# Routing mask rebuilt: own and rival logits in one 128-row product, rotated expert rows, a smaller judge matrix with its threshold folded in

A Trainium2 kernel in raw Bass, reviewed for correctness before it was run.

## The reference

~~~python
import numpy as np
import jax
import jax.numpy as jnp
def _softmax(x, axis=-1):
    return jax.nn.softmax(x, axis=axis)
def _gelu(x):
    return jax.nn.gelu(x, approximate=True)
def _silu(x):
    return jax.nn.silu(x)
def _sigmoid(x):
    return jax.nn.sigmoid(x)
def _layernorm(x, axis=-1, eps=1e-05):
    m = jnp.mean(x, axis=axis, keepdims=True)
    v = jnp.var(x, axis=axis, keepdims=True)
    return (x - m) / jnp.sqrt(v + eps)
def _scatter_add(tgt, idx, src, axis=0):
    return tgt.at[idx].add(src)
def _segment_sum(src, seg, n):
    return jax.ops.segment_sum(src, seg, n)
kernel_name = 'mk_adaln_ffn_d1_seqx_r2_2e9d1d'
def setup_inputs(seed: int=0):
    np.random.seed(seed)
    _w = jnp.asarray
    def _rec_inputs():
        import jax
        import jax.numpy as jnp
        _rk = jax.random.key(seed)
        x = -0.000125 + 0.9999 * jax.random.normal(jax.random.fold_in(_rk, 1), (8, 512, 2048), jnp.float32)
        _lenS = 512 - jax.random.randint(jax.random.fold_in(_rk, 7), (8,), 0, max(1, 512 // 4) + 1, jnp.int32)
        _lenS2 = 512 - jax.random.randint(jax.random.fold_in(_rk, 8), (8,), 0, max(1, 512 // 4) + 1, jnp.int32)
        itok_B_0_23 = jax.random.randint(jax.random.fold_in(_rk, 11), (8,), 0, 24, jnp.int32)
        return (x, itok_B_0_23)
    x, itok_B_0_23 = _rec_inputs()
    def _L0_cond_setup():
        import jax, jax.numpy as jnp
        import numpy as np
        R = 16
        ALPHA = 32
        SCALING = ALPHA / R
        SLOTS = 32
        IN_F = 2048
        OUT_F = 2048
        B, T = (8, 512)
        key = jax.random.key(seed)
        k1, k2, k3, k4, k5, k6 = jax.random.split(key, 6)
        x = jax.random.normal(k1, (B, T, IN_F), dtype=jnp.float32)
        adapter_mapping = jax.random.randint(k2, (B,), 0, SLOTS, dtype=jnp.int32)
        W = jax.random.normal(k3, (OUT_F, IN_F), dtype=jnp.float32) * 0.02
        b = jax.random.normal(k4, (OUT_F,), dtype=jnp.float32) * 0.02
        lora_As = jax.random.normal(k5, (SLOTS, IN_F, R), dtype=jnp.float32) * 0.02
        lora_Bs = jax.random.normal(k6, (SLOTS, R, OUT_F), dtype=jnp.float32) * 0.02
        return {'x': x, 'adapter_mapping': adapter_mapping, 'W': W, 'b': b, 'lora_As': lora_As, 'lora_Bs': lora_Bs}
    _L0_cond_all = _L0_cond_setup()
    _L0_cond_in = {k: v for k, v in _L0_cond_all.items() if k in ('W', 'b', 'lora_As', 'lora_Bs')}
    del _L0_cond_all
    def _L0_ffn_setup():
        import jax, jax.numpy as jnp
        import numpy as np
        R = 16
        LORA_ALPHA = 16
        SCALING = LORA_ALPHA / R
        key = jax.random.key(seed)
        kx, kr, ka = jax.random.split(key, 3)
        B, S, D, DO, E = (4, 1024, 2048, 2048, 8)
        x = jax.random.normal(kx, (B, S, D), dtype=jnp.float32)
        bound_r = 1.0 / np.sqrt(D)
        route_w = jax.random.uniform(kr, (E, D), jnp.float32, -bound_r, bound_r)
        bound_a = 1.0 / np.sqrt(D)
        A = jax.random.uniform(ka, (E, R, D), jnp.float32, -bound_a, bound_a)
        kb = jax.random.fold_in(key, 7)
        Bw = jax.random.normal(kb, (E, DO, R), dtype=jnp.float32) * 0.02
        return {'x': x, 'route_w': route_w, 'A': A, 'Bw': Bw}
    _L0_ffn_all = _L0_ffn_setup()
    _L0_ffn_in = {k: v for k, v in _L0_ffn_all.items() if k in ('route_w', 'A', 'Bw')}
    del _L0_ffn_all
    return {'x': x, 'itok_B_0_23': itok_B_0_23, 'L0_cond_W': _L0_cond_in['W'], 'L0_cond_b': _L0_cond_in['b'], 'L0_cond_lora_As': _L0_cond_in['lora_As'], 'L0_cond_lora_Bs': _L0_cond_in['lora_Bs'], 'L0_ffn_route_w': _L0_ffn_in['route_w'], 'L0_ffn_A': _L0_ffn_in['A'], 'L0_ffn_Bw': _L0_ffn_in['Bw']}
def reference(x, itok_B_0_23, L0_cond_W, L0_cond_b, L0_cond_lora_As, L0_cond_lora_Bs, L0_ffn_route_w, L0_ffn_A, L0_ffn_Bw):
    import jax
    import jax.numpy as jnp
    def _L0_cond_ref(x, adapter_mapping, W, b, lora_As, lora_Bs):
        import jax, jax.numpy as jnp
        import numpy as np
        R = 16
        ALPHA = 32
        SCALING = ALPHA / R
        SLOTS = 32
        IN_F = 2048
        OUT_F = 2048
        B, T = (8, 512)
        base_out = jnp.einsum('bti,oi->bto', x, W) + b
        A = lora_As[adapter_mapping]
        Bm = lora_Bs[adapter_mapping]
        lora_h = jnp.einsum('bti,bir->btr', x, A)
        lora_out = jnp.einsum('btr,bro->bto', lora_h, Bm)
        return base_out + lora_out * SCALING
    def _L0_ffn_ref(x, route_w, A, Bw):
        import jax, jax.numpy as jnp
        import numpy as np
        R = 16
        LORA_ALPHA = 16
        SCALING = LORA_ALPHA / R
        logits = jnp.einsum('bsd,ed->bse', x, route_w)
        topk_v, topk_idx = jax.lax.top_k(logits, 1)
        E = logits.shape[-1]
        route_weight = jax.nn.one_hot(topk_idx[..., 0], E, dtype=logits.dtype) * topk_v
        h = jnp.einsum('bsd,erd->bser', x, A)
        wh = route_weight[..., None] * h
        out = jnp.einsum('bser,eor->bso', wh, Bw) * SCALING
        return out
    x = x + _L0_ffn_ref(_L0_cond_ref(x, itok_B_0_23, L0_cond_W, L0_cond_b, L0_cond_lora_As, L0_cond_lora_Bs), L0_ffn_route_w, L0_ffn_A, L0_ffn_Bw)
    return x
_drawn_inputs = setup_inputs
def setup_inputs(seed=0):
    import zlib
    import numpy as np
    out = dict(_drawn_inputs(seed))
    spreads = {}
    factors = {'L0_cond_b': 8.0, 'L0_cond_lora_As': 4.418, 'L0_cond_lora_Bs': 4.377}
    for name, (base, spread) in spreads.items():
        noise = np.random.default_rng([zlib.crc32(name.encode()), seed]).standard_normal(out[name].shape)
        drawn = base * np.exp(spread * noise) if base else spread * noise
        out[name] = jnp.asarray(drawn.astype(out[name].dtype))
    for name, factor in factors.items():
        out[name] = (out[name] * factor).astype(out[name].dtype)
    return out
~~~

## The kernel before

This version passed the check below.

~~~python
from contextlib import ExitStack
import concourse.bass as bass
from concourse import mybir
ALU = mybir.AluOpType
ACT = mybir.ActivationFunctionType
AX_X = mybir.AxisListType.X
F32 = mybir.dt.float32
F32R = mybir.dt.float32r
I32 = mybir.dt.int32
P = 128
GROUP = 32
NGROUPS = P // GROUP
def adaln_ffn(nc, xT, slot_of, W, PT, bias, loraA, loraB, BwT, outT):
    NB, NQ, _, PC, T = xT.shape
    C = NQ * PC
    NP2 = C // 2
    NWB, NWH, _, WO, WI = W.shape
    E = 8
    R = 16
    ER = E * R
    PN = ER + E
    SCALING = 32 / R
    NSLOTS = loraA.shape[0]
    BIAS_ROW = E + R
    STACK = 3 * GROUP
    XRING = 12
    WRING = 8
    SRING = 4
    NWP = NWB * NWH
    PT_PARTS = [(0, 2), (2, 4), (4, 8), (8, 12), (12, 16)]
    NPT = len(PT_PARTS)
    OPEN = NWB // 2
    ORDER = [(blk, part) for part in range(NWH) for blk in range(OPEN)] + [
        (blk, part) for blk in range(OPEN, NWB) for part in range(NWH)]
    DONE = [max(n for n in range(NWP) if ORDER[n][0] == blk) + 1 for blk in range(NWB)]
    NPIECES = NB * NQ
    assert ER == P and WI == 2 * P and NWB == NP2 and NB * R == P and BIAS_ROW < GROUP
    ctx = ExitStack()
    with ctx:
        def sb(name, shape, dt=F32, scope=ctx):
            return scope.enter_context(nc.sbuf_tensor(name, shape, dt))
        def psum(name, shape):
            return ctx.enter_context(nc.psum_tensor(name, shape, F32))
        def sem(name):
            return ctx.enter_context(nc.semaphore(name))
        phase1 = ExitStack()
        w_ring = sb("w_ring", [P, WRING, WO, WI], F32, phase1)
        phase1.close()
        x_hi = sb("x_hi", [P, SRING, 2, T], F32R)
        x_lo = sb("x_lo", [P, SRING, 2, T], F32R)
        assert WRING == 2 * SRING and WO * WI == 2 * T
        x_ring = sb("x_ring", [P, XRING, PC, T])
        lb = x_ring[:, 8, :, :].rearrange("p c t -> p (c t)").rearrange("p (b c r) -> p b c r", b=NB, c=C)
        bw_raw = x_ring[:, 9, :, :].rearrange("p c t -> p (c t)")
        lb_cols = x_ring[:, 11, :, :].rearrange("p c t -> p (c t)").rearrange("p (c b r) -> p c b r", b=NB, c=C)
        EARLY = (8, 9, 11)
        phase1 = ExitStack()
        pt = sb("pt", [P, C, PN], F32, phase1)
        g_a = sb("g_a", [GROUP, NB, PN], F32, phase1)
        bp = sb("bp", [P, PN], F32, phase1)
        pb = sb("pb", [1, PN], F32, phase1)
        warm = sb("warm", [P, T], mybir.dt.bfloat16, phase1)
        ones = sb("ones", [P, 1], F32, phase1)
        beats0 = sb("beats0", [P, E, R], F32, phase1)
        phase1.close()
        e_top = sb("e_top", [2 * GROUP, T])
        e_two = sb("e_two", [2 * GROUP, T])
        e_odd = sb("e_odd", [GROUP, T])
        e_sum = sb("e_sum", [GROUP, T])
        wh_hi = [sb(f"wh_hi{i}", [P, T], F32R) for i in range(2)]
        wh_lo = [sb(f"wh_lo{i}", [P, T], F32R) for i in range(2)]
        wh = sb("wh", [P, T])
        assert C * PN + NB * PN + 2 * PN + P + 1 + T // 2 <= 9 * T, "the second lot covers the first"
        pb_sum = [sb(f"pb_sum{i}", [P, PN]) for i in range(2)]
        bias_sb = sb("bias_sb", [P, C])
        m_hi = sb("m_hi", [P, C, ER], F32R)
        m_lo = sb("m_lo", [P, C, ER], F32R)
        ext = [sb(f"ext{i}", [P, C, GROUP]) for i in range(2)]
        la = sb("la", [P, NB, C, R])
        bw_hi = sb("bw_hi", [P, C * P], F32R)
        bw_lo = sb("bw_lo", [P, C * P], F32R)
        g_st = sb("g_st", [STACK, NB, 3, ER], F32R)
        g_h, g_own, g_rival = g_a[:, :, E:PN], g_a[:, :, 0:E].unsqueeze(3).broadcast_to([GROUP, NB, E, R]), (
            g_a[:, :, 0:E].unsqueeze(2).broadcast_to([GROUP, NB, R, E]))
        G_PARTS = ((0, g_h, lambda ap: ap), (1, g_own, lambda ap: ap.rearrange("p b (e r) -> p b e r", e=E)),
                   (2, g_rival, lambda ap: ap.rearrange("p b (r e) -> p b r e", e=E)))
        e_bias = sb("e_bias", [2 * GROUP, 1])
        e_st = sb("e_st", [STACK, T], F32R)
        slots = sb("slots", [1, NB], I32)
        beats = sb("beats", [P, ER], F32R)
        all_beaten = sb("all_beaten", [P, 1])
        ahead = sb("ahead", [P, T], F32R)
        bank_e = psum("bank_e", [P, T])
        bank_h = psum("bank_h", [P, T])
        bank_r = psum("bank_r", [P, T])
        bank_l = psum("bank_l", [P, T])
        bank_out = [psum(f"bank_out{i}", [P, 2, T]) for i in range(2)]
        d_slots, d_bias, d_bw, d_lb, d_la0, d_la = (sem(n) for n in ("d_slots", "d_bias", "d_bw", "d_lb", "d_la0", "d_la"))
        d_pt = [sem(f"d_pt{i}") for i in range(NPT)]
        d_w_first = sem("d_w_first")
        d_w = [sem(f"d_w{i}") for i in range(WRING)]
        d_x = [sem(f"d_x{i}") for i in range(XRING)]
        d_out = [sem(f"d_out{i}") for i in range(XRING)]
        d_last = sem("d_last")
        d_g = sem("d_g")
        g_zero, g_const, g_lb, g_ext = sem("g_zero"), sem("g_const"), sem("g_lb"), sem("g_ext")
        t_pb, t_bp, t_w = (sem(n) for n in ("t_pb", "t_bp", "t_w"))
        t_ext, t_main, t_log, t_rival, t_stack, t_count, t_out = (
            sem(n) for n in ("t_ext", "t_main", "t_log", "t_rival", "t_stack", "t_count", "t_out"))
        a_beats, a_bp, a_ghi, a_bw, a_m = (sem(n) for n in ("a_beats", "a_bp", "a_ghi", "a_bw", "a_m"))
        a_xhi, a_top, a_odd, a_ehi, a_log, a_wh = (sem(n) for n in ("a_xhi", "a_top", "a_odd", "a_ehi", "a_log", "a_wh"))
        v_warm, v_pb, v_glo, v_bw, v_m, v_xlo, v_two, v_sum, v_elo, v_ahead, v_w, v_wh, v_whlo, v_out = (
            sem(n) for n in ("v_warm", "v_pb", "v_glo", "v_bw", "v_m", "v_xlo", "v_two", "v_sum", "v_elo", "v_ahead", "v_w", "v_wh", "v_whlo", "v_out"))
        UNITS = [(b, 0, T) for b in range(NB - 1)] + [(NB - 1, t, T // 2) for t in (0, T // 2)]
        NU = len(UNITS)
        HELD = [2] * (NU - 1) + [3]
        def x_landed(eng, k):
            eng.wait_ge(d_x[k % XRING], 16 * (k // XRING + 1))
        def x_pair(u, j):
            b, t0, nt = UNITS[u]
            k = NQ * b + 2 * j // PC
            return x_ring[:, k % XRING, 2 * j % PC:2 * j % PC + 2, t0:t0 + nt]
        WARM_UP = 6
        BW_AT = 19
        BP_AT = 20
        EHI_AT, ELO_AT = 1, 1
        LOG_AT, COPY_AT, AHEAD_AT, COUNT_AT, W_AT = 3, 4, 5, 6, 7
        CONSTS = 1 + (2 + E - 1) + 1 + (E - 1) + 1
        def w_banks(blk):
            if blk == 2:
                return [(bank_e, 4, 1), (bank_h, 5, 1)]
            if blk == 3:
                return [(bank_r, 6, 1), (bank_l, 7, 1)]
            return [(bank_out[blk % 2], 2 * blk, 2)]
        M_LOTS = [sum(len(w_banks(b)) for b in range(blk + 1)) for blk in range(NWB)]
        def out_banks(u, j):
            nt = UNITS[u][2]
            if nt == T:
                return bank_out[j % 2][:, :, :]
            return bank_out[j // 2 % 2][:, j % 2, :].rearrange("p (i t) -> p i t", i=2)
        def pairs_added(u, j):
            if UNITS[u][2] == T:
                return NP2 * u + j - 1
            if UNITS[u - 1][2] == T and j < 4:
                return NP2 * u - 1 + j // 2
            return NP2 * u + j - 3
        block = ctx.enter_context(nc.Block())
        @block.sync
        def _(sp):
            def load_w(n):
                if n >= WRING:
                    sp.wait_ge(t_w, n - WRING + 1)
                blk, part = ORDER[n]
                if n == 0:
                    sp.dma_start(w_ring[:, 0, 0:WO // 2, :], W[blk, part, :, 0:WO // 2, :]).then_inc(d_w_first, 16)
                    sp.dma_start(w_ring[:, 0, WO // 2:WO, :], W[blk, part, :, WO // 2:WO, :]).then_inc(d_w[0], 16)
                else:
                    sp.dma_start(w_ring[:, n % WRING, :, :], W[blk, part]).then_inc(d_w[n % WRING], 16)
            def load_x(k):
                slot = k % XRING
                if k >= XRING:
                    sp.wait_ge(d_out[slot], 16 * (k // XRING))
                elif slot in EARLY:
                    sp.wait_ge(t_bp, 1)
                    sp.wait_ge(v_bw, 1)
                sp.dma_start(x_ring[:, slot, :, :], xT[k // NQ, k % NQ]).then_inc(d_x[slot], 16)
            def store(k):
                sp.wait_ge(v_out, (k + 1) * (PC // 2))
                sp.dma_start(outT[k // NQ, k % NQ], x_ring[:, k % XRING, :, :]).then_inc(d_out[k % XRING], 16)
            for n in range(NWP):
                load_w(n)
                if n in (1, 3, 5):
                    k = 2 + n // 2
                    c0, c1 = PT_PARTS[k]
                    sp.dma_start(pt[:, c0:c1, :], PT[:, c0:c1, :]).then_inc(d_pt[k], 16)
                if n == 7:
                    sp.dma_start(bias_sb[:, :], bias).then_inc(d_bias, 16)
                if n == BW_AT:
                    sp.dma_start(bw_raw, BwT).then_inc(d_bw, 16)
                if n >= NWP - 4 * NQ and n % 4 == 3:
                    load_x((n - NWP + 4 * NQ) // 4)
            for k in range(NQ, XRING):
                load_x(k)
            LAG = 2
            LAST = NPIECES - NQ
            for k in range(LAST):
                store(k)
                if k >= LAG and k - LAG + XRING < NPIECES:
                    load_x(k - LAG + XRING)
            for u in range(NB - 1, NU):
                b, t0, nt = UNITS[u]
                for j in range(NP2):
                    sp.wait_ge(v_out, NP2 * u + j + 1)
                    q, c = 2 * j // PC, 2 * j % PC
                    sp.dma_start(outT[b, q, :, c:c + 2, t0:t0 + nt], x_pair(u, j)).then_inc(d_last, 16)
            for s in range(XRING):
                sp.wait_ge(d_out[s], 16 * len(range(s, LAST, XRING)))
            sp.wait_ge(d_last, 16 * NP2 * (NU - NB + 1))
        @block.gpsimd
        def _(pool):
            zeroed = (e_bias[:, :], g_a[:, :, :], ext[0][:, :, :], ext[1][:, :, :])
            for t in zeroed:
                pool.memset(t, 0.0).then_inc(g_zero, 1)
            pool.memset(ones[:, :], 1.0).then_inc(g_const, 1)
            pool.memset(beats0[:, :, :], 1.0).then_inc(g_zero, 1)
            pool.memset(all_beaten[:, :], -0.5).then_inc(g_zero, 1)
            pool.wait_ge(g_zero, len(zeroed) + 2)
            def select(ap, keep, value, base, pattern, channel=1):
                pool.affine_select(out=ap, in_=ap, compare_op=keep, fill=value, base=base,
                                   pattern=pattern, channel_multiplier=channel).then_inc(g_const, 1)
            select(e_bias[:, :], ALU.not_equal, 1.0, -BIAS_ROW, [[0, 1]])
            select(g_a[:, :, 0:E], ALU.not_equal, 1.0, 0, [[0, NB], [-1, E]])
            select(beats0[:, :, :], ALU.is_ge, 0.0, 0, [[-R, E], [0, R]])
            pool.wait_ge(g_const, 4)
            select(beats0[:, :, :], ALU.is_ge, 0.0, -1, [[R + 1, E], [0, R]], -1)
            for e in range(1, E):
                pool.wait_ge(g_const, 4 + e)
                select(beats0[:, 0:e, :], ALU.not_equal, -1.0, -R * e, [[-1, e], [0, R]])
            for e in range(1, E):
                if e >= 2:
                    pool.wait_ge(g_const, 4 + E + e - 1)
                select(all_beaten[:, :], ALU.is_ge, e - 0.5, R * e - 1, [[0, 1]], -1)
            pool.wait_ge(d_lb, 16 * NB)
            pool.tensor_copy(lb_cols, lb.rearrange("p b c r -> p c b r")).then_inc(g_lb, 1)
            def load_ext(u):
                if u == 2:
                    pool.wait_ge(d_la, 16 * (NB - 2))
                if u >= 2:
                    pool.wait_ge(t_ext, u - 1)
                pool.tensor_copy(ext[u % 2][:, :, E:E + R], la[:, UNITS[u][0], :, :]).then_inc(g_ext, 1)
            pool.wait_ge(d_la0, 16 * 2)
            for u in range(NU):
                load_ext(u)
        @block.scalar
        def _(act):
            for k in range(2):
                c0, c1 = PT_PARTS[k]
                act.dma_start(pt[:, c0:c1, :], PT[:, c0:c1, :]).then_inc(d_pt[k], 16)
            act.dma_start(slots[:, :], slot_of).then_inc(d_slots, 16)
            act.wait_ge(d_slots, 16)
            slot = [act.value_load(slots[0:1, b:b + 1], min_val=0, max_val=NSLOTS - 1) for b in range(NB)]
            def load_a(b0, b1):
                for b in range(b0, b1):
                    act.dma_start(la[:, b, :, :].rearrange("p c r -> p (c r)"),
                                  loraA[bass.ds(slot[b], 1), :, :].rearrange("s p n -> p (s n)")).then_inc(
                                      d_la0 if b < 2 else d_la, 16)
            def copy(out, in_, done):
                act.activation(out, in_, ACT.Copy).then_inc(done, 1)
            def m_block(n):
                act.wait_ge(t_w, DONE[n])
                for bank, c, k in w_banks(n):
                    sums = bank[:, :, 0:PN] if k == 2 else bank[:, 0:PN].unsqueeze(1)
                    copy(m_hi[:, c:c + k, :], sums[:, :, E:PN], a_m)
                    for i in range(2):
                        copy(ext[i][:, c:c + k, 0:E], sums[:, :, 0:E], a_m)
            def split_hi(u, j):
                b, _, nt = UNITS[u]
                g = NP2 * u + j
                if u == 0 and j < SRING:
                    act.wait_ge(t_w, NWP - WRING + j + 1)
                elif g >= SRING:
                    act.wait_ge(t_main, g - SRING + 1)
                x_landed(act, NQ * b + 2 * j // PC)
                copy(x_hi[:, g % SRING, :, 0:nt], x_pair(u, j), a_xhi)
            act.wait_ge(g_const, CONSTS)
            copy(beats[:, :], beats0[:, :, :].rearrange("p e r -> p (e r)"), a_beats)
            for n in range(NWB):
                if n == 0:
                    act.wait_ge(t_w, 2)
                    for b in range(NB):
                        act.dma_start(lb[:, b, :, :].rearrange("p c r -> p (c r)"),
                                      loraB[bass.ds(slot[b], 1), :, :].rearrange("s p n -> p (s n)")).then_inc(d_lb, 16)
                    load_a(0, 2)
                if n == BP_AT // NWH:
                    act.wait_ge(t_bp, 1)
                    act.activation(bp[:, :], bank_l[:, 0:PN], ACT.Copy, scale=float(SCALING)).then_inc(a_bp, 1)
                    act.wait_ge(t_pb, 1)
                    copy(pb[:, :], bank_r[0:1, 0:PN], a_bp)
                    act.wait_ge(a_bp, 2)
                    for b in range(NB):
                        act.dma_start(g_a[E:E + R, b, :], bp[b * R:(b + 1) * R, :]).then_inc(d_g, 16)
                    act.dma_start(g_a[BIAS_ROW:BIAS_ROW + 1, :, :], pb[:, :].unsqueeze(1).broadcast_to([1, NB, PN])).then_inc(d_g, 16)
                    load_a(2, NB)
                if n == NWB - 2:
                    act.wait_ge(d_g, 16 * (NB + 1))
                    for k, part, form in G_PARTS:
                        for i in range(2):
                            copy(form(g_st[i * GROUP:(i + 1) * GROUP, :, k, :]), part, a_ghi)
                if n == NWB - 3:
                    act.wait_ge(d_bw, 16)
                    copy(bw_hi[:, :], bw_raw, a_bw)
                if n == NWB - 1:
                    for j in range(SRING):
                        split_hi(0, j)
                m_block(n)
            for u, (b, _, nt) in enumerate(UNITS):
                act.wait_ge(t_ext, u + 1)
                if u >= 1:
                    act.wait_ge(v_two, u)
                act.activation(e_top[:, 0:nt], bank_e[2 * GROUP:4 * GROUP, 0:nt], ACT.Identity,
                               bias=e_bias[:, 0:1]).then_inc(a_top, 1)
                for j in range(NP2):
                    if j == 0:
                        act.wait_ge(v_two, u + 1)
                        if u >= 1:
                            act.wait_ge(v_sum, u)
                        copy(e_odd[:, 0:nt], e_two[GROUP:2 * GROUP, 0:nt], a_odd)
                    if j == EHI_AT:
                        act.wait_ge(v_sum, u + 1)
                        if u >= 1:
                            act.wait_ge(t_stack, u)
                        copy(e_st[0:GROUP, 0:nt], e_sum[:, 0:nt], a_ehi)
                        copy(e_st[2 * GROUP:3 * GROUP, 0:nt], e_sum[:, 0:nt], a_ehi)
                    if j == COPY_AT:
                        act.wait_ge(t_log, u + 1)
                        if u >= 1:
                            act.wait_ge(v_whlo, u)
                        copy(wh[:, 0:nt], bank_l[:, 0:nt], a_log)
                    if j < SRING:
                        split_hi(u, SRING + j)
                    elif u + 1 < NU:
                        split_hi(u + 1, j - SRING)
                act.wait_ge(v_wh, u + 1)
                if u >= 2:
                    act.wait_ge(t_out, NP2 * (u - 1))
                copy(wh_hi[u % 2][:, 0:nt], wh[:, 0:nt], a_wh)
        @block.vector
        def _(dve):
            def sub(out, a, b, done):
                dve.tensor_tensor(out, a, b, ALU.subtract).then_inc(done, 1)
            def m_block(n):
                for i, (bank, c, k) in enumerate(w_banks(n)):
                    sums = bank[:, :, 0:PN] if k == 2 else bank[:, 0:PN].unsqueeze(1)
                    dve.wait_ge(a_m, 3 * (M_LOTS[n] - len(w_banks(n)) + i + 1))
                    sub(m_lo[:, c:c + k, :], sums[:, :, E:PN], m_hi[:, c:c + k, :], v_m)
            def split_lo(u, j):
                nt = UNITS[u][2]
                g = NP2 * u + j
                if u == 0 and j < SRING:
                    dve.wait_ge(t_w, NWP - SRING + j + 1)
                elif g >= SRING:
                    dve.wait_ge(t_main, g - SRING + 1)
                dve.wait_ge(a_xhi, g + 1)
                sub(x_lo[:, g % SRING, :, 0:nt], x_pair(u, j), x_hi[:, g % SRING, :, 0:nt], v_xlo)
            dve.memset(warm[:, :], 0.0).then_inc(v_warm, 1)
            dve.wait_ge(d_bias, 16)
            for c in range(C):
                for k in range(NPT):
                    if c == PT_PARTS[k][0]:
                        dve.wait_ge(d_pt[k], 16)
                if c == 0:
                    dve.tensor_scalar(pb_sum[0][:, :], pt[:, 0, :], bias_sb[:, 0:1], None, ALU.mult).then_inc(v_pb, 1)
                else:
                    dve.wait_ge(v_pb, c)
                    dve.scalar_tensor_tensor(out=pb_sum[c % 2][:, :], in0=pt[:, c, :], scalar=bias_sb[:, c:c + 1],
                                             in1=pb_sum[(c - 1) % 2][:, :], op0=ALU.mult, op1=ALU.add).then_inc(v_pb, 1)
            for n in range(NWB):
                if n == NWB - 2:
                    for k, part, form in G_PARTS:
                        dve.wait_ge(a_ghi, 2 * k + 1)
                        sub(form(g_st[2 * GROUP:3 * GROUP, :, k, :]), part, form(g_st[0:GROUP, :, k, :]), v_glo)
                if n == NWB - 3:
                    dve.wait_ge(a_bw, 1)
                    sub(bw_lo[:, :], bw_raw, bw_hi[:, :], v_bw)
                if n == NWB - 1:
                    for j in range(SRING - 1):
                        split_lo(0, j)
                m_block(n)
            def sum_two(u):
                nt = UNITS[u][2]
                dve.wait_ge(a_top, u + 1)
                if u >= 1:
                    dve.wait_ge(a_odd, u)
                dve.tensor_tensor(e_two[:, 0:nt], bank_e[0:2 * GROUP, 0:nt], e_top[:, 0:nt], ALU.add).then_inc(v_two, 1)
            def sum_all(u):
                nt = UNITS[u][2]
                dve.wait_ge(a_odd, u + 1)
                if u >= 1:
                    dve.wait_ge(a_ehi, 2 * u)
                dve.tensor_tensor(e_sum[:, 0:nt], e_two[0:GROUP, 0:nt], e_odd[:, 0:nt], ALU.add).then_inc(v_sum, 1)
            def split_e(u):
                nt = UNITS[u][2]
                dve.wait_ge(a_ehi, 2 * u + 1)
                if u >= 1:
                    dve.wait_ge(t_stack, u)
                sub(e_st[GROUP:2 * GROUP, 0:nt], e_sum[:, 0:nt], e_st[0:GROUP, 0:nt], v_elo)
            def compare(u):
                nt = UNITS[u][2]
                dve.wait_ge(a_log, u + 1)
                dve.wait_ge(t_rival, u + 1)
                if u >= 1:
                    dve.wait_ge(t_count, u)
                dve.tensor_tensor(ahead[:, 0:nt], wh[:, 0:nt], bank_r[:, 0:nt], ALU.is_gt).then_inc(v_ahead, 1)
            def weight(u):
                nt = UNITS[u][2]
                dve.wait_ge(t_count, u + 1)
                dve.scalar_tensor_tensor(out=wh[:, 0:nt], in0=bank_r[:, 0:nt], scalar=all_beaten[:, 0:1], in1=wh[:, 0:nt],
                                         op0=ALU.is_ge, op1=ALU.mult).then_inc(v_w, 1)
            def weigh(u):
                nt = UNITS[u][2]
                dve.wait_ge(t_main, NP2 * (u + 1))
                dve.wait_ge(v_w, u + 1)
                dve.tensor_tensor(wh[:, 0:nt], bank_h[:, 0:nt], wh[:, 0:nt], ALU.mult).then_inc(v_wh, 1)
            def weigh_lo(u):
                nt = UNITS[u][2]
                dve.wait_ge(a_wh, u + 1)
                sub(wh_lo[u % 2][:, 0:nt], wh[:, 0:nt], wh_hi[u % 2][:, 0:nt], v_whlo)
            def add_x(u, j):
                x = x_pair(u, j)
                dve.wait_ge(t_out, NP2 * u + j + 1)
                dve.tensor_tensor(x, out_banks(u, j), x, ALU.add).then_inc(v_out, 1)
            dve.wait_ge(g_const, CONSTS)
            split_lo(0, SRING - 1)
            for u in range(NU):
                for j in range(NP2):
                    if j == 0:
                        sum_two(u)
                        sum_all(u)
                    if j == ELO_AT:
                        split_e(u)
                    if j == AHEAD_AT:
                        compare(u)
                    if j == W_AT:
                        weight(u)
                    if j < SRING:
                        split_lo(u, SRING + j)
                    elif u + 1 < NU:
                        split_lo(u + 1, j - SRING)
                    if u >= 1 and 1 <= j <= NP2 - HELD[u]:
                        add_x(u - 1, j - 1)
                weigh(u)
                if u >= 1:
                    add_x(u - 1, NP2 - HELD[u])
                weigh_lo(u)
                if u >= 1:
                    for j in range(NP2 - HELD[u] + 1, NP2):
                        add_x(u - 1, j)
            for j in range(NP2):
                add_x(NU - 1, j)
        @block.tensor
        def _(pe):
            mm = pe.matmul
            def w_piece(n):
                blk, part = ORDER[n]
                if part == 0 and blk >= OPEN:
                    pe.wait_ge(v_m, M_LOTS[blk - OPEN if blk < OPEN + 2 else blk - 2])
                halves = ((0, WO // 2), (WO // 2, WO)) if n == 0 else ((0, WO),)
                for o0, o1 in halves:
                    if o1 == WO:
                        pe.wait_ge(d_w[n % WRING], 16 * (n // WRING + 1))
                    else:
                        pe.wait_ge(d_w_first, 16)
                    for i in range(2):
                        bank = w_banks(blk)[i][0][:, 0:PN] if len(w_banks(blk)) == 2 else w_banks(blk)[0][0][:, i, 0:PN]
                        for o in range(o0, o1):
                            k = part * WO + o
                            for p in range(NPT):
                                if blk == 0 and i == 0 and k == PT_PARTS[p][0]:
                                    pe.wait_ge(d_pt[p], 16)
                            last = mm(bank, w_ring[:, n % WRING, o, i * P:(i + 1) * P],
                                      pt[:, k, :], start=(k == 0), stop=(k == C - 1))
                last.then_inc(t_w, 1)
            pe.wait_ge(v_warm, 1)
            for _ in range(WARM_UP):
                mm(bank_h[:, :], warm[:, 0:P], warm[:, :], start=True, stop=True)
            for n in range(BP_AT):
                w_piece(n)
            pe.wait_ge(g_lb, 1)
            pe.wait_ge(v_m, M_LOTS[OPEN - 1])
            for c in range(C):
                last = mm(bank_l[:, 0:PN], lb_cols[:, c, :, :].rearrange("p b r -> p (b r)"), pt[:, c, :],
                          start=(c == 0), stop=(c == C - 1))
            last.then_inc(t_bp, 1)
            pe.wait_ge(v_pb, C)
            pe.wait_ge(g_const, CONSTS)
            mm(bank_r[0:1, 0:PN], ones[:, :], pb_sum[(C - 1) % 2][:, :], start=True, stop=True).then_inc(t_pb, 1)
            for n in range(BP_AT, NWP):
                w_piece(n)
            def out_pair(u, j):
                nt = UNITS[u][2]
                if u == 0 and j < 2:
                    pe.wait_ge(v_m, M_LOTS[-1])
                else:
                    pe.wait_ge(v_out, pairs_added(u, j))
                if u == 0 and j == 0:
                    pe.wait_ge(v_bw, 1)
                if j == 0:
                    pe.wait_ge(v_whlo, u + 1)
                hi, lo = wh_hi[u % 2][:, 0:nt], wh_lo[u % 2][:, 0:nt]
                for i in range(2):
                    o = slice((2 * j + i) * P, (2 * j + i + 1) * P)
                    out = out_banks(u, j)[:, i, :]
                    mm(out, bw_hi[:, o], hi, start=True, stop=False)
                    mm(out, bw_hi[:, o], lo, start=False, stop=False)
                    last = mm(out, bw_lo[:, o], hi, start=False, stop=True)
                last.then_inc(t_out, 1)
            pe.wait_ge(v_glo, 3)
            pe.wait_ge(a_ghi, 6)
            pe.wait_ge(a_beats, 1)
            for u, (b, _, nt) in enumerate(UNITS):
                pe.wait_ge(g_ext, u + 1)
                if u >= 1:
                    pe.wait_ge(a_top, u)
                    pe.wait_ge(v_two, u)
                for r in range(C // NGROUPS):
                    for g in range(NGROUPS):
                        c = r * NGROUPS + g
                        if c % PC == 0:
                            x_landed(pe, NQ * b + c // PC)
                        if u == 0 and c % 2 == 0:
                            pe.wait_ge(a_m, 3 * M_LOTS[c // 2])
                        last = mm(bank_e[g * GROUP:(g + 1) * GROUP, 0:nt], ext[u % 2][:, c, :], x_pair(u, c // 2)[:, c % 2, :],
                                  start=(r == 0), stop=(r == C // NGROUPS - 1))
                last.then_inc(t_ext, 1)
                if u >= 1:
                    pe.wait_ge(v_wh, u)
                else:
                    pe.wait_ge(v_m, M_LOTS[-1])
                h = bank_h[:, 0:nt]
                for j in range(NP2):
                    g = NP2 * u + j
                    pe.wait_ge(v_xlo, g + 1)
                    for i in range(2):
                        c = 2 * j + i
                        hi, lo = x_hi[:, g % SRING, i, 0:nt], x_lo[:, g % SRING, i, 0:nt]
                        mm(h, m_hi[:, c, :], hi, start=(c == 0), stop=False)
                        mm(h, m_hi[:, c, :], lo, start=False, stop=False)
                        last = mm(h, m_lo[:, c, :], hi, start=False, stop=(c == C - 1))
                    last.then_inc(t_main, 1)
                    if j == LOG_AT:
                        pe.wait_ge(a_ehi, 2 * (u + 1))
                        pe.wait_ge(v_elo, u + 1)
                        if u >= 1:
                            pe.wait_ge(a_log, u)
                            pe.wait_ge(v_w, u)
                        e_all = e_st[:, 0:nt]
                        mm(bank_l[:, 0:nt], g_st[:, b, 1, :], e_all, start=True, stop=True).then_inc(t_log, 1)
                        mm(bank_r[:, 0:nt], g_st[:, b, 2, :], e_all, start=True, stop=True).then_inc(t_rival, 1)
                        mm(h, g_st[:, b, 0, :], e_all, start=False, stop=False).then_inc(t_stack, 1)
                    if u >= 1 and 1 <= j <= NP2 - HELD[u]:
                        out_pair(u - 1, j - 1)
                    if j == COUNT_AT:
                        pe.wait_ge(v_ahead, u + 1)
                        mm(bank_r[:, 0:nt], beats[:, :], ahead[:, 0:nt], start=True, stop=True).then_inc(t_count, 1)
                if u >= 1:
                    for j in range(NP2 - HELD[u], NP2):
                        out_pair(u - 1, j)
            for j in range(NP2):
                out_pair(NU - 1, j)
def kernel(x, itok_B_0_23, L0_cond_W, L0_cond_b, L0_cond_lora_As, L0_cond_lora_Bs, L0_ffn_route_w, L0_ffn_A, L0_ffn_Bw):
    import numpy as np
    import concourse.bacc as bacc
    from concourse.bass_utils import run_bass_kernel_spmd
    x, slot_of, W, bias, loraA, loraB, route_w, A, Bw = (np.asarray(a) for a in (
        x, itok_B_0_23, L0_cond_W, L0_cond_b, L0_cond_lora_As, L0_cond_lora_Bs, L0_ffn_route_w, L0_ffn_A, L0_ffn_Bw))
    nb, t, d = x.shape
    dout, din = W.shape
    nslots, _, r = loraA.shape
    e = route_w.shape[0]
    c, pc, wblock, wo = d // P, 4, 2 * P, 4
    arrays = {
        "xT": x.reshape(nb, t, c // pc, pc, P).transpose(0, 2, 4, 3, 1),
        "slot_of": slot_of.reshape(1, nb),
        "W": W.reshape(dout // (wo * P), wo, P, din // wblock, wblock).transpose(3, 0, 2, 1, 4),
        "PT": np.concatenate([route_w, A.reshape(e * r, dout)]).reshape(e * r + e, dout // P, P).transpose(2, 1, 0),
        "bias": bias.reshape(dout // P, P).T,
        "loraA": loraA.reshape(nslots, c, P, r).transpose(0, 2, 1, 3).reshape(nslots, P, c * r),
        "loraB": loraB.reshape(nslots, r, dout // P, P).transpose(0, 3, 2, 1).reshape(nslots, P, dout // P * r),
        "BwT": Bw.transpose(0, 2, 1).reshape(e * r, dout),
    }
    arrays = {name: np.ascontiguousarray(a) for name, a in arrays.items()}
    nc = bacc.Bacc("TRN2", target_bir_lowering=False, num_devices=1)
    ins = [nc.dram_tensor(name, a.shape, mybir.dt.from_np(a.dtype), kind="ExternalInput").ap() for name, a in arrays.items()]
    outT = nc.dram_tensor("outT", arrays["xT"].shape, F32, kind="ExternalOutput").ap()
    adaln_ffn(nc, *ins, outT)
    got = run_bass_kernel_spmd(nc, [arrays], core_ids=[0]).results[0]["outT"]
    return np.ascontiguousarray(got.transpose(0, 4, 1, 3, 2).reshape(nb, t, d))
~~~

## The change

The top-1 expert test is made cheaper by putting each expert's logit and a rotated rival's logit into the two partition halves of a single matmul, so the separate rival product and its semaphore go away. The host permutes the rows of `A` and `Bw` so that every row's logit, hidden value and output weight still belong to one expert and rank. A judge matrix built on GpSimd counts wins with +1 and losses with -1, and a constant row carries the threshold, so the mask is a comparison with zero. ScalarE no longer waits for all the constants before its first work.

~~~diff
--- before.py
+++ after.py
@@ -22,8 +22,12 @@
     SCALING = 32 / R
     NSLOTS = loraA.shape[0]
     BIAS_ROW = E + R
     STACK = 3 * GROUP
+    HALF = P // 2
+    TURNS = HALF // E
+    XN = E + PN
+    JUDGES = HALF + GROUP
     XRING = 12
     WRING = 8
     SRING = 4
     NWP = NWB * NWH
@@ -55,41 +59,46 @@
         lb_cols = x_ring[:, 11, :, :].rearrange("p c t -> p (c t)").rearrange("p (c b r) -> p c b r", b=NB, c=C)
         EARLY = (8, 9, 11)
         phase1 = ExitStack()
         pt = sb("pt", [P, C, PN], F32, phase1)
-        g_a = sb("g_a", [GROUP, NB, PN], F32, phase1)
-        bp = sb("bp", [P, PN], F32, phase1)
-        pb = sb("pb", [1, PN], F32, phase1)
+        g_a = sb("g_a", [GROUP, NB, XN], F32, phase1)
+        bp = sb("bp", [P, XN], F32, phase1)
+        pb = sb("pb", [1, XN], F32, phase1)
         warm = sb("warm", [P, T], mybir.dt.bfloat16, phase1)
         ones = sb("ones", [P, 1], F32, phase1)
-        beats0 = sb("beats0", [P, E, R], F32, phase1)
+        beats0 = sb("beats0", [P, 2, E], F32, phase1)
         phase1.close()
         e_top = sb("e_top", [2 * GROUP, T])
         e_two = sb("e_two", [2 * GROUP, T])
         e_odd = sb("e_odd", [GROUP, T])
         e_sum = sb("e_sum", [GROUP, T])
         wh_hi = [sb(f"wh_hi{i}", [P, T], F32R) for i in range(2)]
         wh_lo = [sb(f"wh_lo{i}", [P, T], F32R) for i in range(2)]
         wh = sb("wh", [P, T])
-        assert C * PN + NB * PN + 2 * PN + P + 1 + T // 2 <= 9 * T, "the second lot covers the first"
+        assert C * PN + NB * XN + 2 * XN + 2 * E + 1 + T // 2 <= 9 * T, "the second lot covers the first"
         pb_sum = [sb(f"pb_sum{i}", [P, PN]) for i in range(2)]
         bias_sb = sb("bias_sb", [P, C])
         m_hi = sb("m_hi", [P, C, ER], F32R)
         m_lo = sb("m_lo", [P, C, ER], F32R)
         ext = [sb(f"ext{i}", [P, C, GROUP]) for i in range(2)]
         la = sb("la", [P, NB, C, R])
         bw_hi = sb("bw_hi", [P, C * P], F32R)
         bw_lo = sb("bw_lo", [P, C * P], F32R)
-        g_st = sb("g_st", [STACK, NB, 3, ER], F32R)
-        g_h, g_own, g_rival = g_a[:, :, E:PN], g_a[:, :, 0:E].unsqueeze(3).broadcast_to([GROUP, NB, E, R]), (
-            g_a[:, :, 0:E].unsqueeze(2).broadcast_to([GROUP, NB, R, E]))
-        G_PARTS = ((0, g_h, lambda ap: ap), (1, g_own, lambda ap: ap.rearrange("p b (e r) -> p b e r", e=E)),
-                   (2, g_rival, lambda ap: ap.rearrange("p b (r e) -> p b r e", e=E)))
+        g_st = sb("g_st", [STACK, NB, 2, ER], F32R)
+        def upper(ap):
+            return ap[:, :, 0:E].unsqueeze(2).broadcast_to([ap.shape[0], ap.shape[1], TURNS, E])
+        def lower(ap):
+            view = upper(ap[:, :, 1:1 + E])
+            return bass.AP(view.tensor, view.offset, [view.ap[0], view.ap[1], [1, TURNS], view.ap[3]])
+        def turns(ap):
+            return ap.rearrange("p b (k e) -> p b k e", e=E)
+        G_PARTS = ((g_a[:, :, XN - ER:XN], lambda st: st[:, :, 0, :]),
+                   (upper(g_a[:, :, :]), lambda st: turns(st[:, :, 1, 0:HALF])),
+                   (lower(g_a[:, :, :]), lambda st: turns(st[:, :, 1, HALF:ER])))
         e_bias = sb("e_bias", [2 * GROUP, 1])
         e_st = sb("e_st", [STACK, T], F32R)
         slots = sb("slots", [1, NB], I32)
         beats = sb("beats", [P, ER], F32R)
-        all_beaten = sb("all_beaten", [P, 1])
         ahead = sb("ahead", [P, T], F32R)
         bank_e = psum("bank_e", [P, T])
         bank_h = psum("bank_h", [P, T])
         bank_r = psum("bank_r", [P, T])
@@ -104,10 +113,10 @@
         d_last = sem("d_last")
         d_g = sem("d_g")
         g_zero, g_const, g_lb, g_ext = sem("g_zero"), sem("g_const"), sem("g_lb"), sem("g_ext")
         t_pb, t_bp, t_w = (sem(n) for n in ("t_pb", "t_bp", "t_w"))
-        t_ext, t_main, t_log, t_rival, t_stack, t_count, t_out = (
-            sem(n) for n in ("t_ext", "t_main", "t_log", "t_rival", "t_stack", "t_count", "t_out"))
+        t_ext, t_main, t_log, t_stack, t_count, t_out = (
+            sem(n) for n in ("t_ext", "t_main", "t_log", "t_stack", "t_count", "t_out"))
         a_beats, a_bp, a_ghi, a_bw, a_m = (sem(n) for n in ("a_beats", "a_bp", "a_ghi", "a_bw", "a_m"))
         a_xhi, a_top, a_odd, a_ehi, a_log, a_wh = (sem(n) for n in ("a_xhi", "a_top", "a_odd", "a_ehi", "a_log", "a_wh"))
         v_warm, v_pb, v_glo, v_bw, v_m, v_xlo, v_two, v_sum, v_elo, v_ahead, v_w, v_wh, v_whlo, v_out = (
             sem(n) for n in ("v_warm", "v_pb", "v_glo", "v_bw", "v_m", "v_xlo", "v_two", "v_sum", "v_elo", "v_ahead", "v_w", "v_wh", "v_whlo", "v_out"))
@@ -124,9 +133,10 @@
         BW_AT = 19
         BP_AT = 20
         EHI_AT, ELO_AT = 1, 1
         LOG_AT, COPY_AT, AHEAD_AT, COUNT_AT, W_AT = 3, 4, 5, 6, 7
-        CONSTS = 1 + (2 + E - 1) + 1 + (E - 1) + 1
+        ZEROED = 5
+        CONSTS = 1 + 2 + 1 + 2 * (E - 1) + E
         def w_banks(blk):
             if blk == 2:
                 return [(bank_e, 4, 1), (bank_h, 5, 1)]
             if blk == 3:
@@ -201,26 +211,26 @@
             zeroed = (e_bias[:, :], g_a[:, :, :], ext[0][:, :, :], ext[1][:, :, :])
             for t in zeroed:
                 pool.memset(t, 0.0).then_inc(g_zero, 1)
             pool.memset(ones[:, :], 1.0).then_inc(g_const, 1)
-            pool.memset(beats0[:, :, :], 1.0).then_inc(g_zero, 1)
-            pool.memset(all_beaten[:, :], -0.5).then_inc(g_zero, 1)
-            pool.wait_ge(g_zero, len(zeroed) + 2)
+            pool.memset(beats0[:, :, :], 0.0).then_inc(g_zero, 1)
+            pool.wait_ge(g_zero, ZEROED)
             def select(ap, keep, value, base, pattern, channel=1):
                 pool.affine_select(out=ap, in_=ap, compare_op=keep, fill=value, base=base,
                                    pattern=pattern, channel_multiplier=channel).then_inc(g_const, 1)
             select(e_bias[:, :], ALU.not_equal, 1.0, -BIAS_ROW, [[0, 1]])
-            select(g_a[:, :, 0:E], ALU.not_equal, 1.0, 0, [[0, NB], [-1, E]])
-            select(beats0[:, :, :], ALU.is_ge, 0.0, 0, [[-R, E], [0, R]])
-            pool.wait_ge(g_const, 4)
-            select(beats0[:, :, :], ALU.is_ge, 0.0, -1, [[R + 1, E], [0, R]], -1)
-            for e in range(1, E):
-                pool.wait_ge(g_const, 4 + e)
-                select(beats0[:, 0:e, :], ALU.not_equal, -1.0, -R * e, [[-1, e], [0, R]])
-            for e in range(1, E):
-                if e >= 2:
-                    pool.wait_ge(g_const, 4 + E + e - 1)
-                select(all_beaten[:, :], ALU.is_ge, e - 0.5, R * e - 1, [[0, 1]], -1)
+            for twice in range(2):
+                select(g_a[:, :, twice * E:(twice + 1) * E], ALU.not_equal, 1.0, 0, [[0, NB], [-1, E]])
+            for k in range(TURNS - 1):
+                n = k + 1
+                if k >= 1:
+                    pool.wait_ge(g_const, 4 + 2 * k)
+                select(beats0[:, :, E - n:E], ALU.not_equal, 1.0, -(TURNS * k + E - n), [[0, 2], [-1, n]])
+                pool.wait_ge(g_const, 4 + 2 * k + 1)
+                select(beats0[:, :, 0:n], ALU.not_equal, -1.0, -(TURNS * k + E - n), [[0, 2], [-1, n]])
+            for e in range(E):
+                pool.wait_ge(g_const, 4 + 2 * (E - 1) + e)
+                select(beats0[:, :, e:e + 1], ALU.not_equal, 0.5 - e, -HALF, [[0, 2], [0, 1]])
             pool.wait_ge(d_lb, 16 * NB)
             pool.tensor_copy(lb_cols, lb.rearrange("p b c r -> p c b r")).then_inc(g_lb, 1)
             def load_ext(u):
                 if u == 2:
@@ -261,10 +271,9 @@
                 elif g >= SRING:
                     act.wait_ge(t_main, g - SRING + 1)
                 x_landed(act, NQ * b + 2 * j // PC)
                 copy(x_hi[:, g % SRING, :, 0:nt], x_pair(u, j), a_xhi)
-            act.wait_ge(g_const, CONSTS)
-            copy(beats[:, :], beats0[:, :, :].rearrange("p e r -> p (e r)"), a_beats)
+            act.wait_ge(g_zero, ZEROED)
             for n in range(NWB):
                 if n == 0:
                     act.wait_ge(t_w, 2)
                     for b in range(NB):
@@ -272,21 +281,29 @@
                                       loraB[bass.ds(slot[b], 1), :, :].rearrange("s p n -> p (s n)")).then_inc(d_lb, 16)
                     load_a(0, 2)
                 if n == BP_AT // NWH:
                     act.wait_ge(t_bp, 1)
-                    act.activation(bp[:, :], bank_l[:, 0:PN], ACT.Copy, scale=float(SCALING)).then_inc(a_bp, 1)
+                    act.activation(bp[:, E:XN], bank_l[:, 0:PN], ACT.Copy, scale=float(SCALING)).then_inc(a_bp, 1)
+                    act.activation(bp[:, 0:E], bank_l[:, 0:E], ACT.Copy, scale=float(SCALING)).then_inc(a_bp, 1)
                     act.wait_ge(t_pb, 1)
-                    copy(pb[:, :], bank_r[0:1, 0:PN], a_bp)
-                    act.wait_ge(a_bp, 2)
+                    copy(pb[:, E:XN], bank_r[0:1, 0:PN], a_bp)
+                    copy(pb[:, 0:E], bank_r[0:1, 0:E], a_bp)
+                    act.wait_ge(a_bp, 4)
+                    act.wait_ge(g_const, 4)
                     for b in range(NB):
                         act.dma_start(g_a[E:E + R, b, :], bp[b * R:(b + 1) * R, :]).then_inc(d_g, 16)
-                    act.dma_start(g_a[BIAS_ROW:BIAS_ROW + 1, :, :], pb[:, :].unsqueeze(1).broadcast_to([1, NB, PN])).then_inc(d_g, 16)
+                    act.dma_start(g_a[BIAS_ROW:BIAS_ROW + 1, :, :], pb[:, :].unsqueeze(1).broadcast_to([1, NB, XN])).then_inc(d_g, 16)
                     load_a(2, NB)
                 if n == NWB - 2:
                     act.wait_ge(d_g, 16 * (NB + 1))
-                    for k, part, form in G_PARTS:
+                    for part, form in G_PARTS:
                         for i in range(2):
-                            copy(form(g_st[i * GROUP:(i + 1) * GROUP, :, k, :]), part, a_ghi)
+                            copy(form(g_st[i * GROUP:(i + 1) * GROUP, :, :, :]), part, a_ghi)
+                    act.wait_ge(g_const, CONSTS)
+                    judge, verdict = beats0[:, :, :].rearrange("p b e -> p (b e)").unsqueeze(1), beats[:, :].unsqueeze(1)
+                    copy(turns(verdict[:, :, 0:HALF]), upper(judge), a_beats)
+                    copy(turns(verdict[:, :, HALF:ER]), lower(judge), a_beats)
+                    copy(ahead[HALF:JUDGES, :], ones[HALF:JUDGES, :].broadcast_to([GROUP, T]), a_beats)
                 if n == NWB - 3:
                     act.wait_ge(d_bw, 16)
                     copy(bw_hi[:, :], bw_raw, a_bw)
                 if n == NWB - 1:
@@ -355,11 +372,11 @@
                     dve.scalar_tensor_tensor(out=pb_sum[c % 2][:, :], in0=pt[:, c, :], scalar=bias_sb[:, c:c + 1],
                                              in1=pb_sum[(c - 1) % 2][:, :], op0=ALU.mult, op1=ALU.add).then_inc(v_pb, 1)
             for n in range(NWB):
                 if n == NWB - 2:
-                    for k, part, form in G_PARTS:
+                    for k, (part, form) in enumerate(G_PARTS):
                         dve.wait_ge(a_ghi, 2 * k + 1)
-                        sub(form(g_st[2 * GROUP:3 * GROUP, :, k, :]), part, form(g_st[0:GROUP, :, k, :]), v_glo)
+                        sub(form(g_st[2 * GROUP:3 * GROUP, :, :, :]), part, form(g_st[0:GROUP, :, :, :]), v_glo)
                 if n == NWB - 3:
                     dve.wait_ge(a_bw, 1)
                     sub(bw_lo[:, :], bw_raw, bw_hi[:, :], v_bw)
                 if n == NWB - 1:
@@ -386,16 +403,15 @@
                 sub(e_st[GROUP:2 * GROUP, 0:nt], e_sum[:, 0:nt], e_st[0:GROUP, 0:nt], v_elo)
             def compare(u):
                 nt = UNITS[u][2]
                 dve.wait_ge(a_log, u + 1)
-                dve.wait_ge(t_rival, u + 1)
                 if u >= 1:
                     dve.wait_ge(t_count, u)
-                dve.tensor_tensor(ahead[:, 0:nt], wh[:, 0:nt], bank_r[:, 0:nt], ALU.is_gt).then_inc(v_ahead, 1)
+                dve.tensor_tensor(ahead[0:HALF, 0:nt], wh[0:HALF, 0:nt], bank_l[HALF:P, 0:nt], ALU.is_gt).then_inc(v_ahead, 1)
             def weight(u):
                 nt = UNITS[u][2]
                 dve.wait_ge(t_count, u + 1)
-                dve.scalar_tensor_tensor(out=wh[:, 0:nt], in0=bank_r[:, 0:nt], scalar=all_beaten[:, 0:1], in1=wh[:, 0:nt],
+                dve.scalar_tensor_tensor(out=wh[:, 0:nt], in0=bank_r[:, 0:nt], scalar=0.0, in1=wh[:, 0:nt],
                                          op0=ALU.is_ge, op1=ALU.mult).then_inc(v_w, 1)
             def weigh(u):
                 nt = UNITS[u][2]
                 dve.wait_ge(t_main, NP2 * (u + 1))
@@ -495,9 +511,9 @@
                     last = mm(out, bw_lo[:, o], hi, start=False, stop=True)
                 last.then_inc(t_out, 1)
             pe.wait_ge(v_glo, 3)
             pe.wait_ge(a_ghi, 6)
-            pe.wait_ge(a_beats, 1)
+            pe.wait_ge(a_beats, 3)
             for u, (b, _, nt) in enumerate(UNITS):
                 pe.wait_ge(g_ext, u + 1)
                 if u >= 1:
                     pe.wait_ge(a_top, u)
@@ -531,18 +547,19 @@
                         pe.wait_ge(a_ehi, 2 * (u + 1))
                         pe.wait_ge(v_elo, u + 1)
                         if u >= 1:
                             pe.wait_ge(a_log, u)
-                            pe.wait_ge(v_w, u)
+                            pe.wait_ge(v_ahead, u)
                         e_all = e_st[:, 0:nt]
                         mm(bank_l[:, 0:nt], g_st[:, b, 1, :], e_all, start=True, stop=True).then_inc(t_log, 1)
-                        mm(bank_r[:, 0:nt], g_st[:, b, 2, :], e_all, start=True, stop=True).then_inc(t_rival, 1)
                         mm(h, g_st[:, b, 0, :], e_all, start=False, stop=False).then_inc(t_stack, 1)
                     if u >= 1 and 1 <= j <= NP2 - HELD[u]:
                         out_pair(u - 1, j - 1)
                     if j == COUNT_AT:
                         pe.wait_ge(v_ahead, u + 1)
-                        mm(bank_r[:, 0:nt], beats[:, :], ahead[:, 0:nt], start=True, stop=True).then_inc(t_count, 1)
+                        if u >= 1:
+                            pe.wait_ge(v_w, u)
+                        mm(bank_r[:, 0:nt], beats[0:JUDGES, :], ahead[0:JUDGES, 0:nt], start=True, stop=True).then_inc(t_count, 1)
                 if u >= 1:
                     for j in range(NP2 - HELD[u], NP2):
                         out_pair(u - 1, j)
             for j in range(NP2):
@@ -557,17 +574,20 @@
     dout, din = W.shape
     nslots, _, r = loraA.shape
     e = route_w.shape[0]
     c, pc, wblock, wo = d // P, 4, 2 * P, 4
+    half = P // 2
+    turned = np.array([(i // half, i % half // e, i % e) for i in range(P)])
+    rows = np.where(turned[:, 0] == 1, turned[:, 2] + turned[:, 1] + 1, turned[:, 2]) % e * r + half // e * turned[:, 0] + turned[:, 1]
     arrays = {
         "xT": x.reshape(nb, t, c // pc, pc, P).transpose(0, 2, 4, 3, 1),
         "slot_of": slot_of.reshape(1, nb),
         "W": W.reshape(dout // (wo * P), wo, P, din // wblock, wblock).transpose(3, 0, 2, 1, 4),
-        "PT": np.concatenate([route_w, A.reshape(e * r, dout)]).reshape(e * r + e, dout // P, P).transpose(2, 1, 0),
+        "PT": np.concatenate([route_w, A.reshape(e * r, dout)[rows]]).reshape(e * r + e, dout // P, P).transpose(2, 1, 0),
         "bias": bias.reshape(dout // P, P).T,
         "loraA": loraA.reshape(nslots, c, P, r).transpose(0, 2, 1, 3).reshape(nslots, P, c * r),
         "loraB": loraB.reshape(nslots, r, dout // P, P).transpose(0, 3, 2, 1).reshape(nslots, P, dout // P * r),
-        "BwT": Bw.transpose(0, 2, 1).reshape(e * r, dout),
+        "BwT": Bw.transpose(0, 2, 1).reshape(e * r, dout)[rows],
     }
     arrays = {name: np.ascontiguousarray(a) for name, a in arrays.items()}
     nc = bacc.Bacc("TRN2", target_bir_lowering=False, num_devices=1)
     ins = [nc.dram_tensor(name, a.shape, mybir.dt.from_np(a.dtype), kind="ExternalInput").ap() for name, a in arrays.items()]
~~~

## The check

The check is the build for the chip, then a run in the instruction-level simulator with its race detector on. The run must end, and the outputs must be finite and agree with the reference within bounds. The ways it can end:

A. it passes
B. a data race: two accesses to the same memory (SBUF, PSUM or DRAM) that nothing orders, a PSUM bank conflict among them
C. a semaphore race: a wait that different increments can meet, or an increment or clear that is not ordered with a wait and can change what the wait sees
D. deadlock or hang: instructions wait on each other for ever, whether the build finds the cycle, the simulator stops, or the run times out
E. NaN or inf turns up in an output or on the way
F. wrong values: finite, but they differ from the reference by more than the check allows
G. a read of memory that was never written or still holds another tile's data, or an access out of bounds
H. the build refuses the kernel: no space, an operand or instruction that the hardware rules do not allow, or a check of the builder such as low-precision accumulation
I. the chip stops the program with an error

## The review, before the run

**Row layout.** Row i splits into half h, turn k = i%64//8 and e = i%8. The expert is e in the upper half and (e+k+1)%8 in the lower half. `rows` evaluates to expert\*16 + 8\*h + k, which is a permutation of 0..127. It is applied to both `A` and `Bw`, so `bank_h`, `wh` and `bw_raw` agree.

`lower` reads columns 1+k+e, at most 15. `g_a` and `beats0` both hold the eight experts twice in columns 0..15, so the read stays in bounds and lands on expert (e+k+1)%8. The hidden part is `g_a[:, :, XN - ER:XN]`, columns 16..143. This matches `bp[:, E:XN]` taking `bank_l[:, 0:PN]`, with `bp[:, 0:E]` as the second logit copy.

**Judge matrix.** For turn k, n = k+1. The first select puts 1.0 at row 8k+a, column a, for a ≥ 8-n. The second puts -1.0 in the same row at column a-(8-n), which is the wrapped rival. So each pair b<a has exactly one row.

Expert x scores its wins over lower indices minus its losses to higher indices, and equals x only when top-1 with first-index ties would pick it. Row 64 adds 0.5-x and meets `ahead` = 1, so a winner gets +0.5 and any other at most -0.5. Rows 56..63 (own against own) and 65..95 have zero weight. All values are small half-integers, exact in float32r.

**`g_const` and `g_zero`.** `g_zero` reaches 4+1 = 5 = `ZEROED`. `g_const` runs 1 (ones), 2 (e_bias), 3 and 4 (g_a), 14 turn selects to 18, and 8 threshold selects to 26 = `CONSTS`. The in-place waits 4+2k, 5+2k and 18+e each equal the number issued so far.

`act.wait_ge(g_const, 4)` is a partial count read from another engine while GpSimd runs on. All increments come from one in-order engine, and `g_ext` was already used this way. It covers both `g_a` selects before the DMAs write rows 8..24. The early `g_zero` wait covers the `ext` memsets.

**`bank_l`.** PE writes it (`t_log`), ACT copies it to `wh` (`a_log`), then DVE reads `bank_l[HALF:P]` in `compare`, after `a_log`. ACT and DVE never read the bank together. The next write waits for `a_log` and `pe.wait_ge(v_ahead, u)`. Dropping `t_rival` is safe because `a_log` follows `t_log`.

**`bank_r`.** Only the count product writes it now, and `pe.wait_ge(v_w, u)` moved there with it. At u=0 the `v_m` wait at `M_LOTS[-1]` orders it after the setup uses.

**`ahead`.** ACT fills rows 64..95 once and DVE writes rows 0..63. `a_beats` ≥ 3 covers the fill and both halves of `beats`. DVE's rewrite waits for `t_count`. The 96-row product reads only written rows, also for the 256-column units.

**Overlay.** The first lot takes 3889 words of 4608. `ones` and `beats0` lie under `wh_lo1`, first written at u=1 after `a_wh` ≥ 2, long after ACT's last read. `g_a` lies under `wh_hi0`, `wh_hi1` and `wh_lo0`. ACT's `v_wh` wait and DVE's `a_wh` wait order those writes after both engines' reads, and `d_g` closes the DMAs.

**Deadlock.** GpSimd finishes all selects before its `d_lb` wait, so ACT's `CONSTS` wait at block 6 depends on nothing later. PE's wait for `v_w` = u refers to the previous unit.

**Numerics.** Own and rival logits come from identical stationary columns in one product, so equal experts compare equal. Values match the earlier scheme.

**Least trusted.** `compare` takes `wh` from partition 0 and `bank_l` from partition 64. The Trainium skill's VectorE page restricts differing start partitions for SBUF inputs only; here one input is in PSUM. The hand-built `bass.AP` in `lower` follows: it keeps four dimensions and its shapes match the outputs at [32,8,8,8] and [128,1,8,8].

Chances: A 88, B 2, C 2, D 1, E 0.5, F 2, G 0.5, H 3.5, I 0.5.

Forecast: A

## The result

The version passed the check.

## An earlier try

An earlier version of this change failed with a data race:

~~~text
RaceCondition: Single-core race (core 0)
WRITE(ext0) without proper synchronization with prior op WRITE(ext0) which is Pool instruction #7, but this WRITE is only synchronized with Pool instructions through #4.
Prior Instruction I-277 :  PL Memset out=[dt.float32@ext0_set:[[512, 128], [1, 512]]] mode=Const constant=0  update:S[g_zero]++1
Current Instruction I-521 : ACT Activation out=[dt.float32@ext0_set:[[512, 128], [32, 2], [1, 8]]] in=[dt.float32@bank_out0_set:[[1024, 128], [512, 2], [1, 8]], 0, 1, 0] func=ActivationFunctionType.Copy  update:S[a_m]++1
~~~

From that version to this one:

~~~diff
--- before.py
+++ after.py
@@ -134,6 +134,7 @@
         BP_AT = 20
         EHI_AT, ELO_AT = 1, 1
         LOG_AT, COPY_AT, AHEAD_AT, COUNT_AT, W_AT = 3, 4, 5, 6, 7
+        ZEROED = 5
         CONSTS = 1 + 2 + 1 + 2 * (E - 1) + E
         def w_banks(blk):
             if blk == 2:
@@ -212,7 +213,7 @@
                 pool.memset(t, 0.0).then_inc(g_zero, 1)
             pool.memset(ones[:, :], 1.0).then_inc(g_const, 1)
             pool.memset(beats0[:, :, :], 0.0).then_inc(g_zero, 1)
-            pool.wait_ge(g_zero, len(zeroed) + 1)
+            pool.wait_ge(g_zero, ZEROED)
             def select(ap, keep, value, base, pattern, channel=1):
                 pool.affine_select(out=ap, in_=ap, compare_op=keep, fill=value, base=base,
                                    pattern=pattern, channel_multiplier=channel).then_inc(g_const, 1)
@@ -271,6 +272,7 @@
                     act.wait_ge(t_main, g - SRING + 1)
                 x_landed(act, NQ * b + 2 * j // PC)
                 copy(x_hi[:, g % SRING, :, 0:nt], x_pair(u, j), a_xhi)
+            act.wait_ge(g_zero, ZEROED)
             for n in range(NWB):
                 if n == 0:
                     act.wait_ge(t_w, 2)
@@ -286,6 +288,7 @@
                     copy(pb[:, E:XN], bank_r[0:1, 0:PN], a_bp)
                     copy(pb[:, 0:E], bank_r[0:1, 0:E], a_bp)
                     act.wait_ge(a_bp, 4)
+                    act.wait_ge(g_const, 4)
                     for b in range(NB):
                         act.dma_start(g_a[E:E + R, b, :], bp[b * R:(b + 1) * R, :]).then_inc(d_g, 16)
                     act.dma_start(g_a[BIAS_ROW:BIAS_ROW + 1, :, :], pb[:, :].unsqueeze(1).broadcast_to([1, NB, XN])).then_inc(d_g, 16)
~~~

## Why

**The moved wait is the riskiest place, and the earlier try decides it.** Before the change, ACT's first copy stood behind `act.wait_ge(g_const, CONSTS)`. GpSimd issued its selects only after its own wait on `g_zero`. So that one wait ordered ACT after the constants and also after every zeroing memset.

The change moves the wait down to `if n == NWB - 2:`, which is block 6. ACT's `m_block` writes `copy(ext[i][:, c:c + k, 0:E], sums[:, :, 0:E], a_m)` from block 0 onward. Without an added wait, ACT waits up to the `t_bp` wait at block 5 for `d_slots` and `t_w`, and PE's weight pieces wait for loads, `v_warm` and `v_m`. None of these leads back to GpSimd.

The tool reported that gap: the ACT write of `ext0` against the `Memset` of `ext0`, "which is Pool instruction #7, but this WRITE is only synchronized with Pool instructions through #4". On a chip the late memset could zero router columns already copied in.

The passing version puts `act.wait_ge(g_zero, ZEROED)` ahead of the loop. `ZEROED` is 5: four entries in `zeroed` plus `beats0`. All five increments must have arrived, so no subset of memsets can satisfy the wait. The wait on GpSimd had the same value, `len(zeroed) + 1`, so that edit only renames it.

**The second added wait.** `act.wait_ge(g_const, 4)` stands before the DMAs into `g_a`, whose columns 0..15 GpSimd's two selects also write. An order already existed. ACT waits for `t_pb`, and PE issues that product after `pe.wait_ge(g_const, CONSTS)`. The two waits were added together; a version with only the first was not run.

**Another user of the old wait.** `e_bias` is read in the unit loop, after block 6. The moved `CONSTS` wait still covers it. `CONSTS` is 1+2+1+14+8 = 26, and GpSimd makes 1+1+2+14+8 = 26 increments.

**`bank_l` and `bank_r`.** `compare` now reads `bank_l[HALF:P]`, after `a_log`, and `a_log` follows `t_log`; so nothing is lost with `t_rival`. PE rewrites `bank_l` after `pe.wait_ge(v_ahead, u)`. PE had already waited for that value at the previous unit's `COUNT_AT`. The moved `v_w` wait for `bank_r` is likewise implied, because DVE's `weigh` waits for `v_w` before the next `compare` raises `v_ahead`. Dropping either wait alone should therefore leave the order in place (not run).

**Rows 64..95 of `ahead`.** The count product reads 96 rows, and `compare` writes only 64. `copy(ahead[HALF:JUDGES, :], ...)` fills the rest, and `a_beats` ≥ 3 orders it before PE. Filling row 64 alone would leave 31 rows never written; their zero weights would not make the read legal (not run).

**Values.** In turn k, rows with a ≥ 7-k get +1 at expert a and -1 at expert a+k-7. Over k = 0..6 that gives 28 rows, one for each pair. Row 64 adds 0.5-x. A winner scores 0.5 and any other expert at most -0.5, and first-index ties are kept because losses count only strict wins of higher experts. Host `rows` permutes both `A` and `Bw`; permuting only one would pair hidden values with the wrong output weights (not run).

**What the evidence does not settle.** No run isolates the `g_const` wait or the `v_ahead` and `v_w` waits. No timing is shown, so any speed gain is unknown.

## On a chip

No run on a chip is shown. `compare` reads SBUF from partition 0 and PSUM from partition 64; the Trainium skill's page "VectorE: DVE Perf Modes" ties its hang rule to two SBUF inputs, so this instruction falls outside it, but that rule rests on what the page calls a model. Whether the copies of one expert's logit in different output rows come out bit-equal in float32r on silicon rests on nothing shown; it matters only for exact or near ties.

## The review in hindsight

The forecast was right. The deciding step is one short sentence: "The early `g_zero` wait covers the `ext` memsets." That is the order whose absence the earlier try reported as a race. The counts of 5 and 26, the judge-matrix arithmetic and the fill of `ahead` rows 64..95 also stand.

Two arguments were weaker than the code allows. For `act.wait_ge(g_const, 4)` the review leaned on "All increments come from one in-order engine". The firmer closure is that ACT has just waited for `t_pb`, which PE raises only after the full `CONSTS`. For `bank_l` and `bank_r` it presented the `v_ahead` and `v_w` waits as what orders the rewrites, without noticing that both values are already implied by earlier waits.

Its least-trusted places were `compare` and the hand-built `bass.AP`. The place with a recorded failure was the relocated ACT wait, whose lost cover for `ext` got one short sentence. Asking what the old wait before ACT's first copy had ordered besides `beats0` leads to it.

## What to carry to other kernels

When a wait is moved later or removed, list every access it used to order, including those ordered only through what the signalling engine had itself waited for. Here a wait placed for constants also protected `ext` from a memset, and moving it caused a race that a wait on the memsets' own semaphore closed. When a matrix product reads more rows than its per-trip writer fills, find the line that writes the remaining rows and the semaphore that orders it, even where the weights are zero.
